# A change to a kernel

A Trainium2 kernel in raw Bass. Each change is traced through the code before it is run; then its result is given, and at the end why.

## The inputs

From the reference program:

~~~python
kernel_name = 'mk_flamingo_gated_d1_seqx_r8_2db9c7'
~~~

The reference program's inputs, by name, type and shape:

~~~text
x: float32 [4, 256, 256]
ctx_2048: float32 [4, 512, 256]
mask_BxS2_bk0: bool [4, 512]
g_xattn: float32 [1]
g_ffn: float32 [1]
L0_ffn_w1: float32 [1024, 256]
L0_ffn_w2: float32 [256, 1024]
~~~

## The kernel

This version passes the check below. Lines that stand in the diff are not repeated here, as marked.

~~~python
from contextlib import ExitStack
import concourse.bass as bass
from concourse import mybir
F32 = mybir.dt.float32
F32R = mybir.dt.float32r
BF16 = mybir.dt.bfloat16
F16 = mybir.dt.float16
I16 = mybir.dt.int16
ALU = mybir.AluOpType
ACT = mybir.ActivationFunctionType
AX = mybir.AxisListType
P = 128
BANK = 512
EPS = 1e-5
QMAX = 127.0
MASKED = 1e30
def gated_block(nc, x, ctx_in, mask, g_xattn, g_ffn, w1, w2, out):
    B, S, D = x.shape
    M = ctx_in.shape[1]
    H = w1.shape[0]
    RT = S // P
    NT = B * RT
    KD = D // P
    MT = M // P
    HT = H // P
    assert RT == 2 and KD == 2 and MT == 4 and M == BANK and H == 2 * BANK and HT == 8 and B == 4
    HBUF = 4
    EBUF = 4
    WARM = 11
    with ExitStack() as stack:
        def sb(name, shape, dt):
            return stack.enter_context(nc.sbuf_tensor(name, shape, dt))
        def ps(name, shape, dt):
            return stack.enter_context(nc.psum_tensor(name, shape, dt))
        def sem(name):
            return stack.enter_context(nc.semaphore(name))
        x_sb = sb("x_sb", [P, NT, D], F32)
# ... lines 38 to 64 stand in the diff
        ET_hi = sb("ET_hi", [P, EBUF, MT * P], F32R)
        ET_lo = sb("ET_lo", [P, EBUF, MT * P], F32R)
        inv_sum = sb("inv_sum", [P, NT], F32)
        readout_scale = sb("readout_scale", [P, NT], F32)
# ... lines 69 to 74 stand in the diff
        absmax1 = sb("absmax1", [P, NT], F32)
        amax1 = sb("amax1", [P, NT], F32)
        step1 = sb("step1", [P, NT], F32)
        inv_step1 = sb("inv_step1", [P, NT], F32)
        qscale1 = sb("qscale1", [P, NT], F32)
# ... lines 80 to 86 stand in the diff
        w1q = sb("w1q", [P, HT, D], I16)
        w2q = sb("w2q", [P, KD, H], I16)
        w1T = sb("w1T", [P, KD, H], BF16)
        w2T = sb("w2T", [P, HT, D], BF16)
        h = sb("h", [P, HBUF, H], F32)
        absmax2 = sb("absmax2", [P, NT], F32)
        step2 = sb("step2", [P, NT], F32)
        qscale2 = sb("qscale2", [P, NT], F32)
        descale2 = sb("descale2", [P, NT], F32)
# ... lines 96 to 104 stand in the diff
        po = ps("po", [P, 2, BANK], F32)
        def halves(ap):
            return ap.bitcast(I16)
        x_in = [sem(f"x_in{b}") for b in range(B)]
        c_in = [sem(f"c_in{b}") for b in range(B)]
        w_in = [sem(f"w{i + 1}_in") for i in range(2)]
        mask_in = sem("mask_in")
        g_in = sem("g_in")
        out_done = sem("out_done")
# ... lines 114 to 140 stand in the diff
        max_ok = sem("max_ok")
        exp_ok = sem("exp_ok")
        e_tr = sem("e_tr")
        ET_hi_ok = sem("ET_hi_ok")
        ET_lo_ok = sem("ET_lo_ok")
        readout_mm = sem("readout_mm")
        inv_sum_ok = sem("inv_sum_ok")
        readout_scale_ok = sem("readout_scale_ok")
# ... lines 149 to 154 stand in the diff
        absmax1_ok = sem("absmax1_ok")
        amax1_ok = sem("amax1_ok")
        step1_ok = sem("step1_ok")
        inv_step1_ok = sem("inv_step1_ok")
        qscale1_ok = sem("qscale1_ok")
        descale1_ok = sem("descale1_ok")
        q1_ok = sem("q1_ok")
        q1_tr = sem("q1_tr")
        q1T_ok = sem("q1T_ok")
        w_abs_ok = sem("w_abs_ok")
        w_sum_mm = sem("w_sum_mm")
# ... lines 166 to 172 stand in the diff
        gelu_ok = sem("gelu_ok")
        absmax2_ok = sem("absmax2_ok")
        step2_ok = sem("step2_ok")
        qscale2_ok = sem("qscale2_ok")
        descale2_ok = sem("descale2_ok")
        q2_ok = sem("q2_ok")
        q2_tr = sem("q2_tr")
        q2T_ok = sem("q2T_ok")
        ffn_mm = sem("ffn_mm")
        y_ok = sem("y_ok")
        block = stack.enter_context(nc.Block())
# ... lines 184 to 192 stand in the diff
        def _(sp):
            def load_x(b):
                sp.dma_start(x_sb[:, RT * b:RT * b + RT, :],
                             x[b].rearrange("(p i) d -> p i d", i=RT)).then_inc(x_in[b], 16)
            def load_c(b):
                sp.dma_start(c_sb[:, b, :, :],
# ... lines 199 to 205 stand in the diff
            load_x(2)
            load_c(2)
            sp.dma_start(w2_sb[:, :, :], w2.rearrange("(i p) n -> p i n", p=P)).then_inc(w_in[1], 16)
            load_x(3)
            load_c(3)
            for t in range(NT):
                b, i = t // RT, t % RT
                sp.wait_ge(y_ok, t + 1)
                sp.dma_start(out[b].rearrange("(p i) d -> p i d", i=RT)[:, i, :], y[:, t, :]).then_inc(out_done, 16)
            sp.wait_ge(out_done, 16 * NT)
        @block.gpsimd
        def _(pool):
            pool.memset(ident[:, :], 0.0).then_inc(cleared, 1)
            pool.wait_ge(cleared, 1)
# ... lines 220 to 316 stand in the diff
                               halves(q1_bank(b))[:, 0:RT * KD * P].rearrange(
                                   "p (k i r) -> p k i r", k=KD, i=RT), ACT.Copy).then_inc(q1T_ok, 1)
            def gelu(t):
                act.wait_ge(hidden_mm, t + 1)
                act.wait_ge(descale1_ok, t // RT + 1)
                if t >= HBUF:
                    act.wait_ge(q2_ok, t - HBUF + 1)
                n = hidden_banks(t)
                act.activation(h[:, t % HBUF, :], big[:, n:n + 2, :].rearrange("p a n -> p (a n)"), ACT.Gelu,
                               scale=descale1[:, t:t + 1]).then_inc(gelu_ok, 1)
            def copy_q2T(t):
                act.wait_ge(q2_tr, t + 1)
# ... lines 329 to 360 stand in the diff
                gelu(t)
                if t == 5:
                    copy_q1T(B - 1)
                if t >= 2:
                    copy_q2T(t - 2)
            copy_q2T(NT - 2)
            copy_q2T(NT - 1)
        @block.vector
        def _(dve):
            def ln1_stats(b):
                dve.wait_ge(x_in[b], 16)
                for t in range(RT * b, RT * b + RT):
                    dve.bn_stats(stats1[:, t, :], x_sb[:, t, :]).then_inc(stats1_ok, 1)
# ... lines 374 to 388 stand in the diff
                                  ALU.subtract).then_inc(ET_lo_ok, 1)
            def readout_scales(b):
                t = slice(RT * b, RT * b + RT)
                dve.wait_ge(exp_ok, RT * (b + 1))
                dve.reciprocal(inv_sum[:, t], row_sum[:, t]).then_inc(inv_sum_ok, 1)
                dve.wait_ge(inv_sum_ok, b + 1)
                dve.tensor_scalar(readout_scale[:, t], inv_sum[:, t], gate_b[:, b:b + 1], None, ALU.mult)\
                    .then_inc(readout_scale_ok, 1)
            def add_readout(t):
                dve.wait_ge(readout_mm, t + 1)
                if t % RT == 0:
                    dve.wait_ge(readout_scale_ok, t // RT + 1)
                dve.scalar_tensor_tensor(x1[:, t, :], po[:, t % 2, 0:D], readout_scale[:, t:t + 1], x_sb[:, t, :],
                                         ALU.mult, ALU.add).then_inc(x1_ok, 1)
            def ln2_stats(b):
                tiles = range(RT * b, RT * b + RT)
                for t in tiles:
                    dve.wait_ge(x1_ok, t + 1)
                    dve.bn_stats(stats2[:, t, :], x1[:, t, :]).then_inc(stats2_ok, 1)
# ... lines 408 to 417 stand in the diff
            def invert_step1(b):
# ... lines 419 to 439 stand in the diff
                if c < 2:
                    dst = w1T[:, :, 4 * P * c:4 * P * (c + 1)]
                    src = src.rearrange("p (k n) -> p k n", k=KD)
# ... lines 443 to 532 stand in the diff
        def _(pe):
            def transpose_xs(b):
                for k in range(KD):
                    for i in range(RT):
                        t = RT * b + i
                        pe.wait_ge(xs_ok, t + 1)
                        last = pe.transpose(tr[:, 0, (k * RT + i) * P:(k * RT + i + 1) * P],
                                            xs[:, t, k * P:(k + 1) * P], ident[:, :])
                last.then_inc(xs_tr, 1)
# ... lines 542 to 548 stand in the diff
                                            ident[:, :])
# ... lines 550 to 567 stand in the diff
                for j in range(MT):
                    last = pe.transpose(e_bank(t)[:, j * P:(j + 1) * P], E[:, t % EBUF, j * P:(j + 1) * P],
                                        ident[:, :])
                last.then_inc(e_tr, 1)
            def readout(t):
                b, e = t // RT, t % EBUF
                pe.wait_ge(ET_hi_ok, t + 1)
                if t % RT == 0:
                    pe.wait_ge(c_hi_ok, b + 1)
                    pe.wait_ge(c_lo_ok, b + 1)
                if t >= 2:
# ... lines 579 to 589 stand in the diff
                pe.wait_ge(q1_ok, RT * (b + 1))
                dst = q1_bank(b).bitcast(F16)
                for k in range(KD):
                    for i in range(RT):
                        last = pe.transpose(dst[:, (k * RT + i) * P:(k * RT + i + 1) * P],
# ... lines 595 to 601 stand in the diff
                    for j in range(4 if c < 2 else HT):
                        src = w1q[:, 4 * c + j, k * P:(k + 1) * P] if c < 2 else w2q[:, c - 2, j * P:(j + 1) * P]
                        last = pe.transpose(dst[:, n * P:(n + 1) * P], src.bitcast(F16), ident16[:, :])
# ... lines 605 to 616 stand in the diff
                if t >= 2:
                    pe.wait_ge(gelu_ok, t - 1)
                for k in range(KD):
                    for n in range(2):
                        last = pe.matmul(big[:, bank + n, :], q1T[:, k, t, :],
                                         w1T[:, k, n * BANK:(n + 1) * BANK], start=(k == 0), stop=(k == KD - 1))
                last.then_inc(hidden_mm, 1)
            def transpose_q2(t):
                pe.wait_ge(q2_ok, t + 1)
                if t >= 2:
                    pe.wait_ge(q2T_ok, t - 1)
                dst = tr[:, (t + 1) % 2, :].bitcast(F16)
                for j in range(HT):
                    last = pe.transpose(dst[:, j * P:(j + 1) * P], q2[:, t % HBUF, j * P:(j + 1) * P].bitcast(F16),
                                        ident16[:, :])
                last.then_inc(q2_tr, 1)
            def ffn_out(t):
                pe.wait_ge(q2T_ok, t + 1)
                if t >= 2:
                    pe.wait_ge(y_ok, t - 1)
                for j in range(HT):
                    last = pe.matmul(po[:, t % 2, 0:D], q2T[:, t % HBUF, j * P:(j + 1) * P], w2T[:, j, :],
                                     start=(j == 0), stop=(j == HT - 1))
                last.then_inc(ffn_mm, 1)
            pe.wait_ge(warm_ok, 1)
            for _ in range(WARM):
                pe.matmul(po[:, 1, :], warm[:, 0:P], warm[:, :], start=True, stop=True)
# ... lines 644 to 702 stand in the diff
            ffn_out(NT - 1)
_INS = ['x', 'ctx_2048', 'mask_BxS2_bk0', 'g_xattn', 'g_ffn', 'L0_ffn_w1', 'L0_ffn_w2']
_OUTS = [((4, 256, 256), 'float32')]
def kernel(**inputs):
    import numpy as _np
    import concourse.bacc as _bacc
    from concourse import mybir as _mybir
    from concourse.bass_utils import run_bass_kernel_spmd as _run
    nc = _bacc.Bacc("TRN2", target_bir_lowering=False, num_devices=1)
    arrays, args = {}, []
    for name in _INS:
        a = _np.ascontiguousarray(inputs[name])
        arrays[f"in_{name}_dram"] = a
        args.append(nc.dram_tensor(f"in_{name}_dram", a.shape, _mybir.dt.from_np(a.dtype), kind="ExternalInput").ap())
    for i, (shape, dtype) in enumerate(_OUTS):
        dt = _mybir.dt.from_np(_np.dtype(dtype))
        args.append(nc.dram_tensor(f"out_{i}_dram", shape, dt, kind="ExternalOutput").ap())
    gated_block(nc, *args)
    r = _run(nc, [arrays], core_ids=[0])
    got = tuple(r.results[0][f"out_{i}_dram"] for i in range(len(_OUTS)))
    return got[0]
~~~

## The check

Each version is built for the chip and then run in the instruction-level simulator with its race detector on. The run must end, and the outputs must be finite and agree with the reference within bounds. A version can fail by a data race, a semaphore race, a deadlock, NaN or inf, wrong values, a read of memory that it has not written, or a refusal by the build. The simulator fills memory that was never written with NaN and refuses most reads of bytes that still belong to an earlier tile.

## Change 1, to the kernel above

~~~diff
--- before.py
+++ after.py
@@ -38,27 +38,28 @@
         c_sb = sb("c_sb", [P, B, MT, D], F32)
         w1_sb = sb("w1_sb", [P, HT, D], F32)
         w2_sb = sb("w2_sb", [P, KD, H], F32)
-        mask_sb = sb("mask_sb", [B, M], mask.dtype)
+        mask_sb = sb("mask_sb", [P, B * M], mask.dtype)
         ident = sb("ident", [P, P], F32)
         ident16 = sb("ident16", [P, P], F16)
         ones = sb("ones", [P, P], F32)
-        batch_row = sb("batch_row", [P, B, P], BF16)
         power = sb("power", [P, RT], F32)
-        mask_bias = sb("mask_bias", [P, M], BF16)
-        gate_rows = sb("gate_rows", [P, 8], F32)
-        valid = sb("valid", [B, 1], F32)
-        gates = sb("gates", [P, 8], F32)
+        mask_bias = sb("mask_bias", [P, B, M], BF16)
+        valid = sb("valid", [P, B], F32)
+        gates = sb("gates", [P, 2], F32)
         tanh_g = sb("tanh_g", [P, 2], F32)
         gate_b = sb("gate_b", [P, B], F32)
         stats1 = sb("stats1", [P, NT, 6], F32)
         mv1 = sb("mv1", [P, NT, 2], F32)
         var1 = sb("var1", [P, NT], F32)
+        neg_mean1 = sb("neg_mean1", [P, NT], F32)
         rstd1 = sb("rstd1", [P, NT], F32)
         xs = sb("xs", [P, NT, D], F32)
-        xsT = sb("xsT", [P, KD, NT * P], F32)
-        cT = sb("cT", [P, B, KD, M], F32)
-        c_hi = sb("c_hi", [P, B, MT, D], F32R)
-        c_lo = sb("c_lo", [P, B, MT, D], F32R)
+        xsT_hi = sb("xsT_hi", [P, 2, KD, RT * P], F32R)
+        xsT_lo = sb("xsT_lo", [P, 2, KD, RT * P], F32R)
+        cT_hi = sb("cT_hi", [P, 2, KD, M], F32R)
+        cT_lo = sb("cT_lo", [P, 2, KD, M], F32R)
+        c_hi = sb("c_hi", [P, 2, MT, D], F32R)
+        c_lo = sb("c_lo", [P, 2, MT, D], F32R)
         neg_max = sb("neg_max", [P, NT], F32)
         row_sum = sb("row_sum", [P, NT], F32)
         E = sb("E", [P, EBUF, M], F32)
@@ -69,6 +70,7 @@
         x1 = sb("x1", [P, NT, D], F32)
         stats2 = sb("stats2", [P, NT, 6], F32)
         mv2 = sb("mv2", [P, NT, 2], F32)
+        neg_mean2 = sb("neg_mean2", [P, NT], F32)
         var2 = sb("var2", [P, NT], F32)
         rstd2 = sb("rstd2", [P, NT], F32)
         x1c = sb("x1c", [P, NT, D], F32)
@@ -80,7 +82,7 @@
         descale1 = sb("descale1", [P, NT], F32)
         q1 = sb("q1", [P, NT, D], I16)
         q1T = sb("q1T", [P, KD, NT, P], BF16)
-        w_abs = sb("w_abs", [P, 4], F32)
+        w_abs = sb("w_abs", [P, 2], F32)
         w_mean = sb("w_mean", [P, 2], F32)
         w_inv = sb("w_inv", [P, 2], F32)
         k2 = sb("k2", [P, 1], F32)
@@ -96,9 +98,7 @@
         q2 = sb("q2", [P, HBUF, H], I16)
         q2T = sb("q2T", [P, HBUF, H], BF16)
         y = x1c
-        w_junk = h[:, 0, :]
-        w_halves = [[w1_sb[:, 4 * n:4 * n + 4, :].rearrange("p j d -> p (j d)") for n in range(2)],
-                    [w2_sb[:, n, :] for n in range(2)]]
+        w_junk = h[:, 0:2, :].rearrange("p a n -> p (a n)")
         warm = sb("warm", [P, BANK], BF16)
         big = ps("big", [P, 4, BANK], F32)
         tr = ps("tr", [P, 2, BANK], F32)
@@ -114,27 +114,24 @@
         cleared = sem("cleared")
         warm_ok = sem("warm_ok")
         ones_ok = sem("ones_ok")
-        bias_cleared = sem("bias_cleared")
-        gate_rows_cleared = sem("gate_rows_cleared")
         ident_ok = sem("ident_ok")
         ident16_ok = sem("ident16_ok")
-        rows_ok = sem("rows_ok")
         mask_ok = sem("mask_ok")
         valid_ok = sem("valid_ok")
-        gate_rows_ok = sem("gate_rows_ok")
-        gates_mm = sem("gates_mm")
-        gates_ok = sem("gates_ok")
         tanh_ok = sem("tanh_ok")
         gate_b_ok = sem("gate_b_ok")
         stats1_ok = sem("stats1_ok")
         mv1_ok = sem("mv1_ok")
+        neg_mean1_ok = sem("neg_mean1_ok")
         var1_ok = sem("var1_ok")
         rstd1_ok = sem("rstd1_ok")
         xs_ok = sem("xs_ok")
         xs_tr = sem("xs_tr")
-        xsT_ok = sem("xsT_ok")
+        xsT_hi_ok = sem("xsT_hi_ok")
+        xsT_lo_ok = sem("xsT_lo_ok")
         c_tr = sem("c_tr")
-        cT_ok = sem("cT_ok")
+        cT_hi_ok = sem("cT_hi_ok")
+        cT_lo_ok = sem("cT_lo_ok")
         c_hi_ok = sem("c_hi_ok")
         c_lo_ok = sem("c_lo_ok")
         scores_mm = sem("scores_mm")
@@ -149,6 +146,7 @@
         x1_ok = sem("x1_ok")
         stats2_ok = sem("stats2_ok")
         mv2_ok = sem("mv2_ok")
+        neg_mean2_ok = sem("neg_mean2_ok")
         var2_ok = sem("var2_ok")
         rstd2_ok = sem("rstd2_ok")
         x1c_ok = sem("x1c_ok")
@@ -166,7 +164,8 @@
         w_mean_ok = sem("w_mean_ok")
         w_inv_ok = sem("w_inv_ok")
         k2_ok = sem("k2_ok")
-        wq_ok = sem("wq_ok")
+        w1q_ok = sem("w1q_ok")
+        w2q_ok = sem("w2q_ok")
         w_tr = sem("w_tr")
         wT_ok = sem("wT_ok")
         hidden_mm = sem("hidden_mm")
@@ -184,9 +183,9 @@
         def e_bank(t):
             return tr[:, 1, :] if t % RT == 0 else big[:, 0, :]
         def q1_bank(b):
-            return tr[:, 0, :] if b + 1 < B else po[:, 1, :]
+            return (tr[:, 0, :], tr[:, 0, :], po[:, 0, :], po[:, 1, :])[b]
         def w_bank(c):
-            return (big[:, 1, :], big[:, 1, :], tr[:, 0, :], tr[:, 1, :])[c]
+            return (big[:, 1, :], tr[:, 1, :], tr[:, 0, :], tr[:, 1, :])[c]
         def hidden_banks(t):
             return 2 * ((t + 1) % 2)
         @block.sync
@@ -199,7 +198,7 @@
                              ctx_in[b].rearrange("(p j) d -> p j d", j=MT)).then_inc(c_in[b], 16)
             load_x(0)
             load_c(0)
-            sp.dma_start(mask_sb[:, :], mask).then_inc(mask_in, 16)
+            sp.dma_start(mask_sb[:, :], mask.rearrange("b m -> (b m)").partition_broadcast(P)).then_inc(mask_in, 16)
             load_x(1)
             load_c(1)
             sp.dma_start(w1_sb[:, :, :], w1.rearrange("(j p) d -> p j d", p=P)).then_inc(w_in[0], 16)
@@ -220,97 +219,124 @@
             pool.affine_select(out=ident[:, :], in_=ident[:, :], compare_op=ALU.not_equal, fill=1.0, base=0,
                                pattern=[[-1, P]], channel_multiplier=1).then_inc(ident_ok, 1)
             pool.memset(power[:, :], -0.5)
-            pool.memset(batch_row[:, :, :], 0.0).then_inc(cleared, 1)
-            pool.wait_ge(cleared, 2)
-            pool.affine_select(out=batch_row[:, :, :], in_=batch_row[:, :, :], compare_op=ALU.not_equal, fill=1.0,
-                               base=0, pattern=[[-1, B], [0, P]], channel_multiplier=1).then_inc(rows_ok, 1)
             def ln1_rstd(b):
                 t = slice(RT * b, RT * b + RT)
                 pool.wait_ge(mv1_ok, RT * (b + 1))
                 pool.tensor_scalar(var1[:, t], mv1[:, t, 1], EPS, float(D), ALU.add, ALU.mult).then_inc(var1_ok, 1)
+                pool.tensor_scalar(neg_mean1[:, t], mv1[:, t, 0], -1.0, 1.0, ALU.mult, ALU.mult)\
+                    .then_inc(neg_mean1_ok, 1)
                 pool.wait_ge(var1_ok, b + 1)
                 pool.tensor_tensor(rstd1[:, t], var1[:, t], power[:, :], ALU.pow).then_inc(rstd1_ok, 1)
+            def normalise(b):
+                pool.wait_ge(neg_mean1_ok, b + 1)
+                pool.wait_ge(rstd1_ok, b + 1)
+                for t in range(RT * b, RT * b + RT):
+                    pool.tensor_scalar(xs[:, t, :], x_sb[:, t, :], neg_mean1[:, t:t + 1], rstd1[:, t:t + 1],
+                                       ALU.add, ALU.mult).then_inc(xs_ok, 1)
             def split_c_lo(b):
                 pool.wait_ge(c_hi_ok, b + 1)
-                pool.tensor_tensor(c_lo[:, b, :, :], c_sb[:, b, :, :], c_hi[:, b, :, :].bitcast(F32),
+                pool.tensor_tensor(c_lo[:, b % 2, :, :], c_sb[:, b, :, :], c_hi[:, b % 2, :, :].bitcast(F32),
                                    ALU.subtract).then_inc(c_lo_ok, 1)
-            def quant1_scales(b):
+            def centre2(b):
                 t = slice(RT * b, RT * b + RT)
                 pool.wait_ge(mv2_ok, RT * (b + 1))
+                pool.tensor_scalar(neg_mean2[:, t], mv2[:, t, 0], -1.0, 1.0, ALU.mult, ALU.mult)\
+                    .then_inc(neg_mean2_ok, 1)
                 pool.tensor_scalar(var2[:, t], mv2[:, t, 1], EPS, 1.0, ALU.add, ALU.mult).then_inc(var2_ok, 1)
+                pool.wait_ge(neg_mean2_ok, b + 1)
+                for u in range(RT * b, RT * b + RT):
+                    pool.tensor_scalar(x1c[:, u, :], x1[:, u, :], neg_mean2[:, u:u + 1], 1.0, ALU.add, ALU.mult)\
+                        .then_inc(x1c_ok, 1)
                 pool.wait_ge(var2_ok, b + 1)
                 pool.tensor_tensor(rstd2[:, t], var2[:, t], power[:, :], ALU.pow).then_inc(rstd2_ok, 1)
+            def quant1_step(b):
+                t = slice(RT * b, RT * b + RT)
                 pool.wait_ge(rstd2_ok, b + 1)
                 pool.wait_ge(absmax1_ok, b + 1)
                 pool.tensor_tensor(amax1[:, t], absmax1[:, t], rstd2[:, t], ALU.mult).then_inc(amax1_ok, 1)
                 pool.wait_ge(amax1_ok, b + 1)
                 pool.tensor_scalar(step1[:, t], amax1[:, t], EPS, 1.0 / QMAX, ALU.max, ALU.mult)\
                     .then_inc(step1_ok, 1)
+            def quant1(b):
+                t = slice(RT * b, RT * b + RT)
                 pool.wait_ge(inv_step1_ok, b + 1)
                 pool.tensor_tensor(qscale1[:, t], inv_step1[:, t], rstd2[:, t], ALU.mult).then_inc(qscale1_ok, 1)
-            def descale_rows1(b):
-                t = slice(RT * b, RT * b + RT)
-                pool.wait_ge(step1_ok, b + 1)
+                pool.wait_ge(qscale1_ok, b + 1)
+                for u in range(RT * b, RT * b + RT):
+                    pool.tensor_scalar(q1[:, u, :], x1c[:, u, :], qscale1[:, u:u + 1], 1.0, ALU.mult, ALU.mult)\
+                        .then_inc(q1_ok, 1)
                 pool.wait_ge(w_mean_ok, 1)
                 pool.tensor_scalar(descale1[:, t], step1[:, t], w_mean[:, 0:1], 1.0, ALU.mult, ALU.mult)\
                     .then_inc(descale1_ok, 1)
+            def quant2(t):
+                pool.wait_ge(qscale2_ok, t + 1)
+                if t >= HBUF:
+                    pool.wait_ge(q2_tr, t - HBUF + 1)
+                pool.tensor_scalar(q2[:, t % HBUF, :], h[:, t % HBUF, :], qscale2[:, t:t + 1], 1.0,
+                                   ALU.mult, ALU.mult).then_inc(q2_ok, 1)
             ln1_rstd(0)
-            pool.wait_ge(mask_in, 16)
-            pool.wait_ge(bias_cleared, 1)
-            pool.tensor_scalar(mask_bias[0:B, :].rearrange("b (j p) -> b j p", j=MT),
-                               mask_sb[:, :].rearrange("b (p j) -> b j p", j=MT),
-                               MASKED, -MASKED, ALU.mult, ALU.add).then_inc(mask_ok, 1)
+            normalise(0)
             ln1_rstd(1)
+            normalise(1)
             split_c_lo(0)
-            ln1_rstd(2)
-            split_c_lo(1)
-            quant1_scales(0)
-            descale_rows1(0)
-            ln1_rstd(3)
-            split_c_lo(2)
-            quant1_scales(1)
-            descale_rows1(1)
-            split_c_lo(3)
-            quant1_scales(2)
-            descale_rows1(2)
-            pool.wait_ge(k2_ok, 1)
-            for t in range(NT):
-                if t == 3:
-                    quant1_scales(3)
-                    descale_rows1(3)
-                pool.wait_ge(step2_ok, t + 1)
-                pool.tensor_scalar(descale2[:, t:t + 1], step2[:, t:t + 1], k2[:, :], 1.0, ALU.mult, ALU.mult)\
-                    .then_inc(descale2_ok, 1)
+            for b in range(B):
+                if b >= 1:
+                    centre2(b - 1)
+                if b + 2 < B:
+                    ln1_rstd(b + 2)
+                    normalise(b + 2)
+                if b == B - 1:
+                    pool.wait_ge(w_inv_ok, 2)
+                    pool.tensor_scalar(w2q[:, :, :], w2_sb[:, :, :], w_inv[:, 1:2], 1.0, ALU.mult, ALU.mult)\
+                        .then_inc(w2q_ok, 1)
+                if b >= 1:
+                    quant1_step(b - 1)
+                    quant1(b - 1)
+                if b + 1 < B:
+                    split_c_lo(b + 1)
+            centre2(B - 1)
+            quant2(0)
+            quant1_step(B - 1)
+            quant2(1)
+            quant1(B - 1)
+            for t in range(2, NT):
+                quant2(t)
         @block.scalar
         def _(act):
-            def copy_xsT(b):
+            def split_xsT_hi(b):
                 act.wait_ge(xs_tr, b + 1)
-                act.activation(xsT[:, :, RT * P * b:RT * P * (b + 1)],
-                               tr[:, 0, :].rearrange("p (k r) -> p k r", k=KD), ACT.Copy).then_inc(xsT_ok, 1)
-            def copy_cT(b, k):
+                if b >= 2:
+                    act.wait_ge(scores_mm, RT * (b - 1))
+                act.activation(xsT_hi[:, b % 2, :, :], tr[:, 0, :].rearrange("p (k r) -> p k r", k=KD), ACT.Copy)\
+                    .then_inc(xsT_hi_ok, 1)
+            def split_cT_hi(b, k):
                 act.wait_ge(c_tr, KD * b + k + 1)
-                act.activation(cT[:, b, k, :], big[:, 2 + k, :], ACT.Copy).then_inc(cT_ok, 1)
+                if b >= 2:
+                    act.wait_ge(scores_mm, RT * (b - 1))
+                act.activation(cT_hi[:, b % 2, k, :], big[:, 2 + k, :], ACT.Copy).then_inc(cT_hi_ok, 1)
             def split_c_hi(b):
                 act.wait_ge(c_in[b], 16)
-                act.activation(c_hi[:, b, :, :], c_sb[:, b, :, :], ACT.Copy).then_inc(c_hi_ok, 1)
+                if b >= 2:
+                    act.wait_ge(readout_mm, RT * (b - 1))
+                act.activation(c_hi[:, b % 2, :, :], c_sb[:, b, :, :], ACT.Copy).then_inc(c_hi_ok, 1)
             def exp(t):
                 act.wait_ge(max_ok, t + 1)
-                if t >= EBUF:
-                    act.wait_ge(e_tr, t - EBUF + 1)
-                act.activation(E[:, t % EBUF, :], big[:, t % RT, :], ACT.Exp, bias=neg_max[:, t:t + 1],
+                act.activation(E[:, t % EBUF, :], E[:, t % EBUF, :], ACT.Exp, bias=neg_max[:, t:t + 1], scale=-1.0,
                                accum_out=row_sum[:, t:t + 1]).then_inc(exp_ok, 1)
             def split_ET_hi(t):
                 act.wait_ge(e_tr, t + 1)
                 if t >= EBUF:
                     act.wait_ge(readout_mm, t - EBUF + 1)
                 act.activation(ET_hi[:, t % EBUF, :], e_bank(t), ACT.Copy).then_inc(ET_hi_ok, 1)
-            def weight_abs(i, half):
-                n = 2 * i + half
+            def weight_abs(i):
                 act.wait_ge(w_in[i], 16)
-                if n > 0:
-                    act.wait_ge(w_abs_ok, n)
-                act.activation(w_junk, w_halves[i][half], ACT.Abs, accum_out=w_abs[:, n:n + 1])\
-                    .then_inc(w_abs_ok, 1)
+                if i == 1:
+                    act.wait_ge(w_abs_ok, 1)
+                act.activation(w_junk, (w1_sb, w2_sb)[i][:, :, :].rearrange("p a n -> p (a n)"), ACT.Abs,
+                               accum_out=w_abs[:, i:i + 1]).then_inc(w_abs_ok, 1)
+            def quant_weight1():
+                act.wait_ge(w_inv_ok, 1)
+                act.activation(w1q[:, :, :], w1_sb[:, :, :], ACT.Copy, scale=w_inv[:, 0:1]).then_inc(w1q_ok, 1)
             def copy_q1T(b):
                 act.wait_ge(q1_tr, b + 1)
                 act.activation(q1T[:, :, RT * b:RT * b + RT, :],
@@ -329,32 +355,40 @@
                 if t >= HBUF:
                     act.wait_ge(ffn_mm, t - HBUF + 1)
                 act.activation(q2T[:, t % HBUF, :], halves(tr[:, (t + 1) % 2, :]), ACT.Copy).then_inc(q2T_ok, 1)
-            act.wait_ge(gate_rows_cleared, 1)
-            act.dma_start(gate_rows[0:1, B:B + 1], g_xattn.rearrange("(a n) -> a n", a=1)).then_inc(g_in, 16)
-            act.dma_start(gate_rows[0:1, B + 1:B + 2], g_ffn.rearrange("(a n) -> a n", a=1)).then_inc(g_in, 16)
-            copy_cT(0, 0)
-            copy_cT(0, 1)
-            copy_xsT(0)
-            split_c_hi(0)
+            act.dma_start(gates[:, 0:1], g_xattn.partition_broadcast(P)).then_inc(g_in, 16)
+            act.dma_start(gates[:, 1:2], g_ffn.partition_broadcast(P)).then_inc(g_in, 16)
+            split_cT_hi(0, 0)
+            split_cT_hi(0, 1)
+            split_xsT_hi(0)
+            act.wait_ge(mask_in, 16)
+            for b in range(B):
+                act.activation(mask_bias[:, b, :].rearrange("q (j p) -> q j p", j=MT),
+                               mask_sb[:, M * b:M * (b + 1)].rearrange("q (p j) -> q j p", j=MT),
+                               ACT.Copy, scale=MASKED, bias=-MASKED).then_inc(mask_ok, 1)
+                if b == 0:
+                    split_c_hi(0)
+                    act.wait_ge(g_in, 32)
+                    act.activation(tanh_g[:, :], gates[:, :], ACT.Tanh).then_inc(tanh_ok, 1)
+                    exp(0)
+                    exp(1)
             for b in range(B):
                 if b >= 2:
                     copy_q1T(b - 2)
-                exp(RT * b)
-                if b < 2:
-                    weight_abs(b, 0)
-                exp(RT * b + 1)
-                if b == 0:
-                    act.wait_ge(gates_ok, 1)
-                    act.activation(tanh_g[:, :], gates[:, B:B + 2], ACT.Tanh).then_inc(tanh_ok, 1)
+                if b >= 1:
+                    exp(RT * b)
+                    exp(RT * b + 1)
                 split_ET_hi(RT * b)
                 split_ET_hi(RT * b + 1)
                 if b + 1 < B:
-                    copy_xsT(b + 1)
-                    copy_cT(b + 1, 0)
-                    copy_cT(b + 1, 1)
+                    split_xsT_hi(b + 1)
+                    split_cT_hi(b + 1, 0)
+                    split_cT_hi(b + 1, 1)
                     split_c_hi(b + 1)
-                if b < 2:
-                    weight_abs(b, 1)
+                if b == 0:
+                    weight_abs(0)
+                if b == 1:
+                    quant_weight1()
+                    weight_abs(1)
             gelu(0)
             copy_q1T(B - 2)
             for t in range(1, NT):
@@ -374,15 +408,23 @@
                 for t in range(RT * b, RT * b + RT):
                     dve.wait_ge(stats1_ok, t + 1)
                     dve.bn_aggr(mv1[:, t, :], stats1[:, t, :]).then_inc(mv1_ok, 1)
-            def normalise(b):
-                dve.wait_ge(rstd1_ok, b + 1)
-                for t in range(RT * b, RT * b + RT):
-                    dve.tensor_scalar(xs[:, t, :], x_sb[:, t, :], mv1[:, t, 0:1], rstd1[:, t:t + 1],
-                                      ALU.subtract, ALU.mult).then_inc(xs_ok, 1)
-            def row_max(t):
+            def mask_and_max(t):
                 dve.wait_ge(scores_mm, t + 1)
-                dve.tensor_reduce(neg_max[:, t:t + 1], big[:, t % RT, :], AX.X, ALU.max, negate=True)\
-                    .then_inc(max_ok, 1)
+                if t % RT == 0:
+                    dve.wait_ge(mask_ok, t // RT + 1)
+                if t >= EBUF:
+                    dve.wait_ge(e_tr, t - EBUF + 1)
+                dve.tensor_tensor_reduce(out=E[:, t % EBUF, :], in0=big[:, t % RT, :], in1=mask_bias[:, t // RT, :],
+                                         scale=-1.0, scalar=3e38, op0=ALU.add, op1=ALU.min,
+                                         accum_out=neg_max[:, t:t + 1]).then_inc(max_ok, 1)
+            def split_xsT_lo(b):
+                dve.wait_ge(xsT_hi_ok, b + 1)
+                dve.tensor_tensor(xsT_lo[:, b % 2, :, :], tr[:, 0, :].rearrange("p (k r) -> p k r", k=KD),
+                                  xsT_hi[:, b % 2, :, :].bitcast(F32), ALU.subtract).then_inc(xsT_lo_ok, 1)
+            def split_cT_lo(b, k):
+                dve.wait_ge(cT_hi_ok, KD * b + k + 1)
+                dve.tensor_tensor(cT_lo[:, b % 2, k, :], big[:, 2 + k, :], cT_hi[:, b % 2, k, :].bitcast(F32),
+                                  ALU.subtract).then_inc(cT_lo_ok, 1)
             def split_ET_lo(t):
                 dve.wait_ge(ET_hi_ok, t + 1)
                 dve.tensor_tensor(ET_lo[:, t % EBUF, :], e_bank(t), ET_hi[:, t % EBUF, :].bitcast(F32),
@@ -408,10 +450,7 @@
                 for t in tiles:
                     dve.wait_ge(stats2_ok, t + 1)
                     dve.bn_aggr(mv2[:, t, :], stats2[:, t, :]).then_inc(mv2_ok, 1)
-                for t in tiles:
-                    dve.wait_ge(mv2_ok, t + 1)
-                    dve.tensor_scalar(x1c[:, t, :], x1[:, t, :], mv2[:, t, 0:1], None, ALU.subtract)\
-                        .then_inc(x1c_ok, 1)
+            def row_absmax(b):
                 dve.wait_ge(x1c_ok, RT * (b + 1))
                 dve.tensor_reduce(absmax1[:, RT * b:RT * b + RT], x1c[:, RT * b:RT * b + RT, :], AX.X, ALU.max,
                                   apply_absolute_value=True).then_inc(absmax1_ok, 1)
@@ -419,21 +458,12 @@
                 t = slice(RT * b, RT * b + RT)
                 dve.wait_ge(step1_ok, b + 1)
                 dve.reciprocal(inv_step1[:, t], step1[:, t]).then_inc(inv_step1_ok, 1)
-            def quant1(b):
-                dve.wait_ge(qscale1_ok, b + 1)
-                for t in range(RT * b, RT * b + RT):
-                    dve.tensor_scalar(q1[:, t, :], x1c[:, t, :], qscale1[:, t:t + 1], QMAX, ALU.mult, ALU.min)\
-                        .then_inc(q1_ok, 1)
             def weight_mean(i):
                 dve.wait_ge(w_sum_mm, i + 1)
                 dve.tensor_scalar(w_mean[:, i:i + 1], tr[:, 1, 0:1], 1.0 / (H * D), EPS, ALU.mult, ALU.max)\
                     .then_inc(w_mean_ok, 1)
                 dve.wait_ge(w_mean_ok, i + 1)
                 dve.reciprocal(w_inv[:, i:i + 1], w_mean[:, i:i + 1]).then_inc(w_inv_ok, 1)
-            def quant_weight(i, wq, w):
-                dve.wait_ge(w_inv_ok, i + 1)
-                dve.tensor_scalar(wq[:, :, :], w[:, :, :], w_inv[:, i:i + 1], 1.0, ALU.mult, ALU.min)\
-                    .then_inc(wq_ok, 1)
             def copy_wT(c):
                 dve.wait_ge(w_tr, c + 1)
                 src = halves(w_bank(c))
@@ -443,90 +473,85 @@
                 else:
                     dst = w2T[:, :, P * (c - 2):P * (c - 1)]
                     src = src.rearrange("p (j n) -> p j n", j=HT)
-                dve.tensor_scalar(dst, src, -1.0, None, ALU.max).then_inc(wT_ok, 1)
+                dve.tensor_scalar(dst, src, -1.0, 1.0, ALU.max, ALU.min).then_inc(wT_ok, 1)
             def hidden_absmax(t):
                 dve.wait_ge(gelu_ok, t + 1)
                 dve.tensor_reduce(absmax2[:, t:t + 1], h[:, t % HBUF, :], AX.X, ALU.max,
                                   apply_absolute_value=True).then_inc(absmax2_ok, 1)
+            def quant2_scales(t):
                 dve.wait_ge(absmax2_ok, t + 1)
                 dve.tensor_scalar(step2[:, t:t + 1], absmax2[:, t:t + 1], EPS, 1.0 / QMAX, ALU.max, ALU.mult)\
                     .then_inc(step2_ok, 1)
                 dve.wait_ge(step2_ok, t + 1)
                 dve.reciprocal(qscale2[:, t:t + 1], step2[:, t:t + 1]).then_inc(qscale2_ok, 1)
-            def quant2(t):
-                dve.wait_ge(qscale2_ok, t + 1)
-                if t >= HBUF:
-                    dve.wait_ge(q2_tr, t - HBUF + 1)
-                dve.tensor_scalar(q2[:, t % HBUF, :], h[:, t % HBUF, :], qscale2[:, t:t + 1], QMAX,
-                                  ALU.mult, ALU.min).then_inc(q2_ok, 1)
+                dve.tensor_scalar(descale2[:, t:t + 1], step2[:, t:t + 1], k2[:, :], None, ALU.mult)\
+                    .then_inc(descale2_ok, 1)
             def add_ffn(t):
                 dve.wait_ge(ffn_mm, t + 1)
                 dve.wait_ge(descale2_ok, t + 1)
                 dve.scalar_tensor_tensor(y[:, t, :], po[:, t % 2, 0:D], descale2[:, t:t + 1], x1[:, t, :],
                                          ALU.mult, ALU.add).then_inc(y_ok, 1)
             dve.memset(warm[:, :], 0.0).then_inc(warm_ok, 1)
-            dve.memset(gate_rows[:, :], 0.0).then_inc(gate_rows_cleared, 1)
-            dve.memset(mask_bias[:, :], 0.0).then_inc(bias_cleared, 1)
             dve.memset(ones[:, :], 1.0).then_inc(ones_ok, 1)
             ln1_stats(0)
             dve.wait_ge(ident_ok, 1)
             dve.tensor_copy(ident16[:, :], ident[:, :]).then_inc(ident16_ok, 1)
-            normalise(0)
+            split_cT_lo(0, 0)
+            split_cT_lo(0, 1)
+            split_xsT_lo(0)
             ln1_stats(1)
-            dve.wait_ge(mask_in, 16)
-            dve.tensor_reduce(valid[:, :], mask_sb[:, :], AX.X, ALU.max).then_inc(valid_ok, 1)
-            dve.wait_ge(valid_ok, 1)
-            dve.wait_ge(gate_rows_cleared, 1)
-            dve.tensor_scalar(gate_rows[0:B, 0:B], ident[0:B, 0:B], valid[:, :], None, ALU.mult)\
-                .then_inc(gate_rows_ok, 1)
-            normalise(1)
             for b in range(B):
-                if b >= 2:
-                    copy_wT(b - 2)
+                if b + 1 < B:
+                    mask_and_max(RT * b)
                 if b >= 1:
                     ln2_stats(b - 1)
-                row_max(RT * b)
+                if b == 0:
+                    dve.wait_ge(mask_in, 16)
+                    dve.tensor_reduce(valid[:, :], mask_sb[:, :].rearrange("p (b m) -> p b m", b=B), AX.X, ALU.max)\
+                        .then_inc(valid_ok, 1)
+                if b + 1 == B:
+                    mask_and_max(RT * b)
+                mask_and_max(RT * b + 1)
                 if b + 2 < B:
                     ln1_stats(b + 2)
-                row_max(RT * b + 1)
+                if b in (1, 3):
+                    weight_mean(b // 2)
+                if b >= 1:
+                    row_absmax(b - 1)
+                if b == 3:
+                    dve.tensor_tensor(k2[:, :], w_mean[:, 1:2], tanh_g[:, 1:2], ALU.mult).then_inc(k2_ok, 1)
                 if b == 0:
-                    dve.wait_ge(gates_mm, 1)
-                    dve.tensor_copy(gates[:, :], tr[:, 1, 0:8]).then_inc(gates_ok, 1)
-                if 1 <= b < 3:
-                    weight_mean(b - 1)
-                if b >= 1:
-                    invert_step1(b - 1)
-                if b == B - 1:
-                    copy_wT(2)
-                if b == 0:
+                    dve.wait_ge(valid_ok, 1)
                     dve.wait_ge(tanh_ok, 1)
-                    dve.tensor_scalar(gate_b[:, :], gates[:, 0:B], tanh_g[:, 0:1], None, ALU.mult)\
+                    dve.tensor_scalar(gate_b[:, :], valid[:, :], tanh_g[:, 0:1], None, ALU.mult)\
                         .then_inc(gate_b_ok, 1)
                     dve.wait_ge(gate_b_ok, 1)
                 readout_scales(b)
                 split_ET_lo(RT * b)
                 split_ET_lo(RT * b + 1)
                 if b >= 1:
-                    quant1(b - 1)
-                if b + 2 < B:
-                    normalise(b + 2)
-                if b == 1:
-                    quant_weight(0, w1q, w1_sb)
-                if b == 2:
-                    quant_weight(1, w2q, w2_sb)
-                    dve.tensor_tensor(k2[:, :], w_mean[:, 1:2], tanh_g[:, 1:2], ALU.mult).then_inc(k2_ok, 1)
+                    invert_step1(b - 1)
+                if b + 1 < B:
+                    split_xsT_lo(b + 1)
+                    split_cT_lo(b + 1, 0)
                 add_readout(RT * b)
+                if b + 1 < B:
+                    split_cT_lo(b + 1, 1)
+                if b >= 2:
+                    copy_wT(2 * (b - 2))
                 add_readout(RT * b + 1)
-            copy_wT(3)
+                if b >= 2:
+                    copy_wT(2 * (b - 2) + 1)
+            ln2_stats(B - 1)
             for t in range(NT + 2):
                 if t < NT:
                     hidden_absmax(t)
-                    quant2(t)
                 if t == 1:
-                    ln2_stats(B - 1)
+                    row_absmax(B - 1)
                 if t == 2:
                     invert_step1(B - 1)
-                    quant1(B - 1)
+                if t < NT:
+                    quant2_scales(t)
                 if t >= 2:
                     add_ffn(t - 2)
         @block.tensor
@@ -542,7 +567,7 @@
             def transpose_ctx(b):
                 pe.wait_ge(c_in[b], 16)
                 if b >= 1:
-                    pe.wait_ge(cT_ok, KD * b)
+                    pe.wait_ge(cT_lo_ok, KD * b)
                 for k in range(KD):
                     for j in range(MT):
                         last = pe.transpose(big[:, 2 + k, j * P:(j + 1) * P], c_sb[:, b, j, k * P:(k + 1) * P],
@@ -550,18 +575,25 @@
                     last.then_inc(c_tr, 1)
             def scores(t):
                 b = t // RT
-                pe.wait_ge(xsT_ok, b + 1)
-                if t % RT == 0 and t >= RT:
+                buf, rows = b % 2, slice((t % RT) * P, (t % RT + 1) * P)
+                if t % RT == 0 and b >= 1:
                     pe.wait_ge(ET_lo_ok, t)
-                if t % RT == 1 and b >= 2:
-                    pe.wait_ge(wT_ok, b - 1)
-                elif t % RT == 1 and b == 1:
-                    pe.wait_ge(exp_ok, t - 1)
-                pe.matmul(big[:, t % RT, :], batch_row[:, b, :], mask_bias[:, :], start=True, stop=False)
+                if t % RT == 1 and b == 3:
+                    pe.wait_ge(wT_ok, 1)
+                elif t % RT == 1 and b >= 1:
+                    pe.wait_ge(max_ok, t - 1)
+                dst = big[:, t % RT, :]
+                pe.wait_ge(xsT_hi_ok, b + 1)
                 for k in range(KD):
-                    pe.wait_ge(cT_ok, KD * b + k + 1)
-                    last = pe.matmul(big[:, t % RT, :], xsT[:, k, t * P:(t + 1) * P], cT[:, b, k, :],
-                                     start=False, stop=(k == KD - 1))
+                    pe.wait_ge(cT_hi_ok, KD * b + k + 1)
+                    pe.matmul(dst, xsT_hi[:, buf, k, rows], cT_hi[:, buf, k, :], start=(k == 0), stop=False)
+                pe.wait_ge(xsT_lo_ok, b + 1)
+                for k in range(KD):
+                    pe.matmul(dst, xsT_lo[:, buf, k, rows], cT_hi[:, buf, k, :], start=False, stop=False)
+                for k in range(KD):
+                    pe.wait_ge(cT_lo_ok, KD * b + k + 1)
+                    last = pe.matmul(dst, xsT_hi[:, buf, k, rows], cT_lo[:, buf, k, :], start=False,
+                                     stop=(k == KD - 1))
                 last.then_inc(scores_mm, 1)
             def transpose_E(t):
                 pe.wait_ge(exp_ok, t + 1)
@@ -579,11 +611,11 @@
                     pe.wait_ge(x1_ok, t - 1)
                 dst = po[:, t % 2, 0:D]
                 for j in range(MT):
-                    pe.matmul(dst, ET_hi[:, e, j * P:(j + 1) * P], c_hi[:, b, j, :], start=(j == 0), stop=False)
-                    pe.matmul(dst, ET_hi[:, e, j * P:(j + 1) * P], c_lo[:, b, j, :], start=False, stop=False)
+                    pe.matmul(dst, ET_hi[:, e, j * P:(j + 1) * P], c_hi[:, b % 2, j, :], start=(j == 0), stop=False)
+                    pe.matmul(dst, ET_hi[:, e, j * P:(j + 1) * P], c_lo[:, b % 2, j, :], start=False, stop=False)
                 pe.wait_ge(ET_lo_ok, t + 1)
                 for j in range(MT):
-                    last = pe.matmul(dst, ET_lo[:, e, j * P:(j + 1) * P], c_hi[:, b, j, :], start=False,
+                    last = pe.matmul(dst, ET_lo[:, e, j * P:(j + 1) * P], c_hi[:, b % 2, j, :], start=False,
                                      stop=(j == MT - 1))
                 last.then_inc(readout_mm, 1)
             def transpose_q1(b):
@@ -595,7 +627,7 @@
                                             q1[:, RT * b + i, k * P:(k + 1) * P].bitcast(F16), ident16[:, :])
                 last.then_inc(q1_tr, 1)
             def transpose_w(c):
-                pe.wait_ge(wq_ok, 1 if c < 2 else 2)
+                pe.wait_ge(w1q_ok if c < 2 else w2q_ok, 1)
                 dst = w_bank(c).bitcast(F16)
                 n = 0
                 for k in range(KD if c < 2 else 1):
@@ -605,12 +637,8 @@
                         n += 1
                 last.then_inc(w_tr, 1)
             def sum_weight_abs(i):
-                pe.wait_ge(w_abs_ok, 2 * (i + 1))
-                pe.wait_ge(ET_lo_ok, RT * i + 1)
-                for half in range(2):
-                    last = pe.matmul(tr[:, 1, 0:1], ones[:, :], w_abs[:, 2 * i + half:2 * i + half + 1],
-                                     start=(half == 0), stop=(half == 1))
-                last.then_inc(w_sum_mm, 1)
+                pe.wait_ge(w_abs_ok, i + 1)
+                pe.matmul(tr[:, 1, 0:1], ones[:, :], w_abs[:, i:i + 1], start=True, stop=True).then_inc(w_sum_mm, 1)
             def hidden(t):
                 b, bank = t // RT, hidden_banks(t)
                 pe.wait_ge(q1T_ok, b + 1)
@@ -644,59 +672,59 @@
             pe.wait_ge(ident_ok, 1)
             transpose_ctx(0)
             transpose_xs(0)
-            pe.wait_ge(rows_ok, 1)
-            pe.wait_ge(mask_ok, 1)
             pe.wait_ge(ident16_ok, 1)
             for b in range(B):
                 scores(RT * b)
                 scores(RT * b + 1)
-                if b == 0:
-                    pe.wait_ge(gate_rows_ok, 1)
-                    pe.wait_ge(g_in, 32)
+                if b == 1:
                     pe.wait_ge(ones_ok, 1)
-                    pe.matmul(tr[:, 1, 0:8], ones[:, :], gate_rows[:, :], start=True, stop=True)\
-                        .then_inc(gates_mm, 1)
-                    pe.wait_ge(xsT_ok, 1)
-                if 1 <= b < 3:
-                    sum_weight_abs(b - 1)
-                if b >= 2:
+                    pe.wait_ge(ET_lo_ok, 1)
+                    sum_weight_abs(0)
+                if b == 3:
+                    pe.wait_ge(wT_ok, 2)
+                    sum_weight_abs(1)
+                if b < 2:
+                    pe.wait_ge(xsT_lo_ok, b + 1)
+                else:
                     pe.wait_ge(q1T_ok, b - 1)
                 if b + 1 < B:
                     transpose_xs(b + 1)
                     transpose_ctx(b + 1)
                 else:
-                    pe.wait_ge(wT_ok, 2)
                     hidden(0)
-                    transpose_w(2)
-                if b == 0:
-                    pe.wait_ge(gates_ok, 1)
-                elif b < 3:
-                    pe.wait_ge(w_mean_ok, b)
+                if b in (1, 3):
+                    pe.wait_ge(w_mean_ok, b // 2 + 1)
                 transpose_E(RT * b)
                 transpose_E(RT * b + 1)
+                if b == 2:
+                    transpose_w(0)
                 readout(RT * b)
+                if b == 2:
+                    pe.wait_ge(ET_lo_ok, RT * b + 1)
+                    transpose_w(1)
+                if b == 3:
+                    transpose_w(2)
                 readout(RT * b + 1)
-                if b >= 1:
-                    if b + 1 < B:
-                        pe.wait_ge(xsT_ok, b + 2)
-                    else:
-                        pe.wait_ge(wT_ok, 3)
+                if b == 3:
+                    pe.wait_ge(x1_ok, RT * b + 1)
                     transpose_q1(b - 1)
-                    transpose_w(b - 1 if b + 1 < B else 3)
+                    pe.wait_ge(ET_lo_ok, RT * b + 1)
+                    transpose_w(3)
+                elif b >= 1:
+                    pe.wait_ge(xsT_lo_ok, b + 2)
+                    transpose_q1(b - 1)
             pe.wait_ge(ET_lo_ok, NT)
             hidden(1)
             hidden(2)
             pe.wait_ge(wT_ok, 4)
             for t in range(NT):
-                if t == 1:
-                    pe.wait_ge(q1T_ok, B - 1)
                 transpose_q2(t)
                 if t + 3 < NT:
                     if t == 3:
                         pe.wait_ge(y_ok, 2)
                         transpose_q1(B - 1)
                     hidden(t + 3)
-                if t == 0:
+                if t == 1:
                     pe.wait_ge(x1_ok, NT)
                 if t >= 1:
                     ffn_out(t - 1)
~~~

### Trace

1. Hunks in order.
- Buffers: `mask_sb` becomes [P, B*M] and `mask_bias` [P, B, M]. `gates` and `valid` are per partition, `batch_row` and `gate_rows` go. `xsT`, `cT`, `c_hi` and `c_lo` become hi/lo pairs with two slots.
- `w_junk` covers `h` slots 0 and 1. `w_abs` has 2 columns.
- Semaphores: new `neg_mean1_ok`, `neg_mean2_ok`, `xsT_hi_ok/lo_ok`, `cT_hi_ok/lo_ok`, `w1q_ok`, `w2q_ok`.
- Banks: `q1_bank` is tr0, tr0, po0, po1. `w_bank` is big1, tr1, tr0, tr1.
- Pool takes normalise, centring, q1, q2, `w2q`. ACT takes hi splits, mask bias, `w1q`. DVE takes `mask_and_max` and lo splits. PE does three-product scores.

2. Space, large items in bytes per partition, a 4-byte mask assumed. x, w1, w2, mask, xs, x1, x1c, E, ET_hi, ET_lo, cT pair, c pair, q2 and q2T: 16 × 8192 = 131072. c_sb and h: 32768. mask_bias, xsT pair, q1, q1T, w1q, w2q, w1T, w2T: 9 × 4096 = 36864. warm, ident, ones, ident16: 2304. Total 203008, plus under 2 KiB of small ones. The Trainium skill's SBUF page leaves about 208 KiB (212992), so nearly 8 KiB remain.

3. Softmax arithmetic. `mask_and_max` writes E = -(score + bias) and takes the minimum, which is -max. `exp` uses `scale=-1.0, bias=neg_max`, giving exp(s - max). A masked column gives exp(-1e30) = 0. A fully masked row has E = 1e30 throughout, giving exp(0) = 1, and `gate_b` holds valid = 0. The bias comes from `scale=MASKED, bias=-MASKED`: exactly 0 or about -1e30. The "(p j) -> j p" order matches the `c_sb` load. Values hold and stay finite.

4. Operand legality. `tensor_tensor_reduce` has one PSUM input and one SBUF input; the lo splits likewise. Pool's new operands (`x_sb`, `x1`, `x1c`, `h`, `w2_sb`) are all SBUF. ACT reads PSUM and writes SBUF. The mask broadcast is a DMA from DRAM. Legal.

5. Does dropping `QMAX, ALU.min` matter? |x|·qscale can exceed 127 only by rounding error, and int16 storage gives 127. Weights lose the early clamp at 1, but `copy_wT` now does `-1.0, 1.0, ALU.max, ALU.min`. The transpose only moves 16-bit patterns. How Pool and ACT round to I16 is not stated by the Trainium skill; a difference there is the residual value risk.

6. Two-slot reuse. `split_cT_hi(2,k)` waits `scores_mm` ≥ 2, so scores 0 and 1 are finished; b=3 waits 4. `cT_lo` follows through `cT_hi_ok`. `xsT` has the same wait. `c_hi(2)` waits `readout_mm` ≥ 2, and `c_lo(2)` follows `c_hi_ok` ≥ 3. E at t=4 waits `e_tr` ≥ 1. Every overwrite has its reader waited for.

7. PSUM tr0. xs(1) waits `xsT_lo_ok` 1 and xs(2) waits 2; the DVE read follows the ACT read through `xsT_hi_ok`. q1(0) at b=1 waits `xsT_lo_ok` 3; xs(3) waits `q1T_ok` 1; q1(1) waits `xsT_lo_ok` 4. `transpose_w(2)` comes after `q1T_ok` 2, waited at b=3. `transpose_q2(1)` comes after `wT_ok` 4. Closed.

8. PSUM tr1. E(0); at b=1 `ET_lo_ok` ≥ 1, then the w sum; E(2) after `w_mean_ok` 1. E(4) follows scores(4)'s `ET_lo_ok` ≥ 4. `transpose_w(1)` waits `ET_lo_ok` ≥ 5. The second sum waits `wT_ok` 2; E(6) waits `w_mean_ok` 2; `transpose_w(3)` waits `ET_lo_ok` ≥ 7; q2(0) waits `wT_ok` 4. No two engines meet there.

9. PSUM big. scores(2) waits `ET_lo_ok` 2, so E(1) has left big0. scores(3) and (5) wait `max_ok` 2 and 4. `transpose_w(0)` on big1 follows E(5), whose `exp_ok` 6 implies `max_ok` 6; scores(7) waits `wT_ok` 1. `transpose_ctx(b)` waits `cT_lo_ok` KD·b. hidden(0) on banks 2 and 3 follows scores(7), which waited `cT_lo_ok` 8. hidden(1) on banks 0 and 1 waits `ET_lo_ok` 8.

10. PSUM po. q1(2) on po0 waits `x1_ok` 7. `ffn_out(0)` runs at t=1 after hidden(4), which waits `q1T_ok` 3, and after `x1_ok` 8. q1(3) on po1 waits `y_ok` 2; hidden(6) then waits `q1T_ok` 4 before `ffn_out(3)`. Closed.

11. `k2_ok` has lost its waiter: Pool's wait went with its descale loop. DVE now reads `k2` in `quant2_scales`. Is the read ordered? The Vector page warns that a same-engine read-after-write without a semaphore can be stale when nothing intervenes. Here more than a dozen DVE instructions stand between, and `dve.wait_ge(absmax2_ok, t + 1)` waits for a later DVE instruction. The skill calls this queue strict FIFO, so completion of that later one covers `k2`. Likewise `power` has no increment of its own, but `var1_ok` comes from a later Pool instruction, so Pool's wait for it covers `power`.

12. `w_junk` against gelu(0): hidden(0) follows `sum_weight_abs(1)`, which waited `w_abs_ok` 2. `y = x1c`: `add_ffn(t)` follows `ffn_mm`, which descends from q1. gelu(4) into h slot 0 waits `q2_ok` 1, and that descends from the absmax read. Closed.

13. Deadlock, b=0: DVE splits cT and xsT, PE scores 0 and 1, DVE maxima after `mask_ok` 1, ACT exp, E transposes, ET splits. `split_xsT_lo(1)` needs xs(1), which PE issues before E(0). It proceeds.
b=1: `weight_mean(0)` needs w_abs(0), the end of ACT's b=0. Pool's `quant1(0)` needs `inv_step1_ok`, which DVE issues after `step1_ok`. `transpose_q1(0)` follows.
b=3: Pool waits `w_inv_ok` 2, from DVE after `w_sum_mm` 2, from PE after `wT_ok` 2, from DVE's b=2. `transpose_w(2)` stands before readout(7), and DVE orders `add_readout(6)`, `copy_wT(2)`, `add_readout(7)` to match. `row_absmax(2)` needs only `centre2(2)`, which Pool issues before its `w_inv_ok` wait. Not circular.

14. Tail: Pool runs quant2(0), `quant1_step(3)`, quant2(1), `quant1(3)`. DVE gives qscale2(0), `row_absmax(3)` at t=1, `invert_step1(3)` at t=2 before qscale2(2). q2(2) needs `quant1(3)`, met at t=2. PE at t=3 needs `y_ok` 2, from `add_ffn(1)` after `ffn_out(1)` at t=2. ACT's `copy_q1T(3)` follows gelu(5), issued by PE at t=2. It ends.

15. Weighing: no fault was followed to a failure. The riskiest access is `k2` read by DVE with no wait on `k2_ok`; `dve.wait_ge(absmax2_ok, t + 1)` closes it. Next is int16 rounding on Pool and ACT. The version is expected to pass.

Verdict before the run: it passes the check (chance of passing: 82 in 100).

### Result

The version passed the check.

## Why change 1 passed

A near version was refused by the build:

~~~text
AssertionError: ran out of SBUF while allocating tensor q2T (dt.bfloat16[128, 4, 1024]); need 8192B, have 7360B (base=221984, top=229344)
  line 746, in kernel: gated_block(nc, *args)
  line 99, in gated_block: q2T = sb("q2T", [P, HBUF, H], BF16)
  line 32, in sb: return stack.enter_context(nc.sbuf_tensor(name, shape, dt))
~~~

From that version to this one:

~~~diff
--- before.py
+++ after.py
@@ -59,6 +59,6 @@
         cT_hi = sb("cT_hi", [P, 2, KD, M], F32R)
         cT_lo = sb("cT_lo", [P, 2, KD, M], F32R)
-        c_hi = sb("c_hi", [P, B, MT, D], F32R)
-        c_lo = sb("c_lo", [P, B, MT, D], F32R)
+        c_hi = sb("c_hi", [P, 2, MT, D], F32R)
+        c_lo = sb("c_lo", [P, 2, MT, D], F32R)
         neg_max = sb("neg_max", [P, NT], F32)
         row_sum = sb("row_sum", [P, NT], F32)
@@ -236,5 +236,5 @@
             def split_c_lo(b):
                 pool.wait_ge(c_hi_ok, b + 1)
-                pool.tensor_tensor(c_lo[:, b, :, :], c_sb[:, b, :, :], c_hi[:, b, :, :].bitcast(F32),
+                pool.tensor_tensor(c_lo[:, b % 2, :, :], c_sb[:, b, :, :], c_hi[:, b % 2, :, :].bitcast(F32),
                                    ALU.subtract).then_inc(c_lo_ok, 1)
             def centre2(b):
@@ -317,5 +317,7 @@
             def split_c_hi(b):
                 act.wait_ge(c_in[b], 16)
-                act.activation(c_hi[:, b, :, :], c_sb[:, b, :, :], ACT.Copy).then_inc(c_hi_ok, 1)
+                if b >= 2:
+                    act.wait_ge(readout_mm, RT * (b - 1))
+                act.activation(c_hi[:, b % 2, :, :], c_sb[:, b, :, :], ACT.Copy).then_inc(c_hi_ok, 1)
             def exp(t):
                 act.wait_ge(max_ok, t + 1)
@@ -610,9 +612,9 @@
                 dst = po[:, t % 2, 0:D]
                 for j in range(MT):
-                    pe.matmul(dst, ET_hi[:, e, j * P:(j + 1) * P], c_hi[:, b, j, :], start=(j == 0), stop=False)
-                    pe.matmul(dst, ET_hi[:, e, j * P:(j + 1) * P], c_lo[:, b, j, :], start=False, stop=False)
+                    pe.matmul(dst, ET_hi[:, e, j * P:(j + 1) * P], c_hi[:, b % 2, j, :], start=(j == 0), stop=False)
+                    pe.matmul(dst, ET_hi[:, e, j * P:(j + 1) * P], c_lo[:, b % 2, j, :], start=False, stop=False)
                 pe.wait_ge(ET_lo_ok, t + 1)
                 for j in range(MT):
-                    last = pe.matmul(dst, ET_lo[:, e, j * P:(j + 1) * P], c_hi[:, b, j, :], start=False,
+                    last = pe.matmul(dst, ET_lo[:, e, j * P:(j + 1) * P], c_hi[:, b % 2, j, :], start=False,
                                      stop=(j == MT - 1))
                 last.then_inc(readout_mm, 1)
~~~

The tightest place is SBUF space. The near version declared `c_hi` and `c_lo` as `[P, B, MT, D]`, 4·4·256·4 = 16384 B per partition each. The message stops it at `q2T`: "need 8192B, have 7360B", which is 832 B short, with `warm` (1024 B) still to be placed.

This version declares `[P, 2, MT, D]`, 8192 B each, and frees 16384 B. If nothing else differs, the base before `q2T` falls from 221984 to 205600. After `q2T` and `warm` it reaches 214816, under the printed top of 229344. The rule, that the base after the last tensor must stay under the top, comes from the message.

Two slots bring a reuse risk. Slot 0 of `c_hi` is read by readout(0) and readout(1), then rewritten for b = 2. `act.wait_ge(readout_mm, RT * (b - 1))` asks for 2 at b = 2 and 4 at b = 3, so the readers have finished. `c_lo` is written only after `pool.wait_ge(c_hi_ok, b + 1)`, which carries that order over to Pool. The shrunken declaration without this wait was not run.

On a chip. No chip run of this version is shown, and a pass in the simulator leaves that open.

The trace in hindsight. The forecast was right. Step 6 decided the slot reuse, with the correct values 2 and 4; the pass settles it for the simulator.

Step 2 is false on room: "nearly 8 KiB remain". The message prints top=229344, and its base implies an end at 214816, leaving 14528 B. The listed items do sum to 203008, with a 4-byte mask assumed; the end at 214816 is where the last tensor stops, not a total of sizes.

Step 14 is false at "gelu(5), issued by PE at t=2": ACT issues gelu(5); PE issues hidden(5) at t = 2. The order stands.

The rounding doubt in step 5 rested on unstated behaviour; the pass settles it for the simulator only.

To carry over. When a change splits operands into hi and lo copies and cuts their slots to fit SBUF, total the bytes against the allocator's own limit. Then check that each slot's next write waits for the last reader of the batch two before.
